# A change to a kernel

A Trainium2 kernel in raw Bass. Each change is traced through the code before it is run; then its result is given, and at the end why.

## The inputs

From the reference program:

~~~python
kernel_name = 'mk_gnn_resnorm_d2_gnn_r8_d2e7c8'
~~~

The reference program's inputs, by name, type and shape:

~~~text
x: float32 [6250, 64]
src: int32 [206250]
dst: int32 [206250]
edge_attr_64: float32 [206250, 64]
L0_gnn_W_l1: float32 [64, 128]
L0_gnn_b_l1: float32 [128]
L0_gnn_W_r1: float32 [64, 128]
L0_gnn_W_l2: float32 [128, 128]
L0_gnn_b_l2: float32 [128]
L0_gnn_W_r2: float32 [128, 128]
L0_gnn_W_out: float32 [128, 64]
L0_gnn_b_out: float32 [64]
L1_gnn_u: float32 [256, 64]
L1_gnn_W1a: float32 [128, 64]
L1_gnn_b1a: float32 [64]
L1_gnn_W1b: float32 [64, 64]
L1_gnn_b1b: float32 [64]
L1_gnn_W2a: float32 [192, 64]
L1_gnn_b2a: float32 [64]
L1_gnn_W2b: float32 [64, 64]
L1_gnn_b2b: float32 [64]
~~~

## The kernel

This version passes the check below. Parts that the changes do not touch are left out, as marked.

~~~python
from contextlib import ExitStack
import math
import concourse.bass as bass
from concourse import mybir
F32 = mybir.dt.float32
BF16 = mybir.dt.bfloat16
FP16 = mybir.dt.float16
I32 = mybir.dt.int32
I16 = mybir.dt.int16
ALU = mybir.AluOpType
ACT = mybir.ActivationFunctionType
AX_X = mybir.AxisListType.X
P = 128
N = 6250
E = 206250
F = 64
H = 128
EPS = 1e-5
ALPHA = 1.6732632423543772848170429916717
SCALE = 1.0507009873554804934193349852946
LN_ALPHA = math.log(ALPHA)
SRC_BLOCKS = -(-N // P)
GROUP = 8
CODES = SRC_BLOCKS * GROUP
CHUNKS = 3
ROW = 32
WROWS = CHUNKS * P // ROW
EPP = 51 * ROW
TROWS = P * EPP // ROW
NO_NODE = 20000
SB_GROUPS = 56
SBN = SB_GROUPS * GROUP
NSB = 14
PAIRS = NSB // 2
BODIES = 7
BG = SB_GROUPS // BODIES
BH = SRC_BLOCKS // BODIES
SLOTS = 4
CH = 112
NCH = SBN // CH
NPAD = NSB * SBN
EG = 1024
EJ = EG // P
NEG = -(-E // EG)
ETAIL = E - (NEG - 1) * EG
WIN = 64
GN = 250
GE = 1250
assert N % GN == 0 and E % GE == 0
assert NPAD >= N and SRC_BLOCKS == BODIES * BH and NCH * CH == SBN
def build(nc, x, src, dst, edge_attr, Wl1, bl1, Wr1, Wl2, bl2, Wr2, Wout, bout,
          u, W1a, b1a, W1b, b1b, W2a, b2a, W2b, b2b, out, PH=9):
    def dram(name, shape, dt):
        return nc.dram_tensor(name, shape, dt, kind="Internal").ap()
# ... lines 55 to 60 left out
    with ExitStack() as ctx:
        def sb(name, shape, dt):
            return ctx.enter_context(nc.sbuf_tensor(name, shape, dt))
        def sem(name):
            return ctx.enter_context(nc.semaphore(name))
        def bank(name, shape, dt=F32):
            return ctx.enter_context(nc.psum_tensor(name, shape, dt))
# ... lines 68 to 87 left out
        x2all = ar2[0:CH, 0:NSB * NCH * F].rearrange("p (m c f) -> p m c f", c=NCH, f=F)
        q2all = ar2[0:CH, NSB * NCH * F:2 * NSB * NCH * F].rearrange("p (m c f) -> p m c f", c=NCH, f=F)
# ... lines 90 to 102 left out
        ident = sb("ident", [P, P], F32)
        zrow = sb("zrow", [P, 512], BF16)
        aggS = sb("aggS", [P, 2, SBN], F32)
        agg3S = sb("agg3S", [F + 1, 2, SBN], F32)
# ... lines 107 to 114 left out
        inv = sb("inv", [CH, NSB, NCH], F32)
# ... lines 116 to 127 left out
        W1bs, W2am, W2au, W2bs = (sb(n, [F, F], F32) for n in ("W1bs", "W2am", "W2au", "W2bs"))
        b1as, b2as, b2bs = (sb(n, [CH, F], F32) for n in ("b1as", "b2as", "b2bs"))
# ... lines 130 to 133 left out
        Wc = sb("Wc", [F + 1, F], F32)
        c2 = sb("c2", [CH, F], F32)
        ln_alpha = sb("ln_alpha", [P, 1], F32)
        eps_t = sb("eps_t", [P, 1], F32)
# ... lines 138 to 142 left out
        def over(at, n, dt):
            return A_raw[:, at // 2:(at + n * 4) // 2].bitcast(dt)
# ... lines 145 to 157 left out
        at = [0]
        def edge_buf(n, parts=P):
            w = A_raw[0:parts, 2 * at[0]:2 * (at[0] + n)].bitcast(F32)
            at[0] += n
            return w
        NB = 3
        acc = edge_buf(N + WIN, F + 1)
        attr, gath, attrT = ([edge_buf(EJ * F)] for _ in range(3))
        zs, ex, rl = (edge_buf(EJ * F) for _ in range(3))
        msg = [edge_buf(EJ * (F + 1)).rearrange("p (j f) -> p j f", j=EJ)]
        attr += [edge_buf(EJ * F) for _ in range(NB - 1)]
        gath += [edge_buf(EJ * F) for _ in range(NB - 1)]
        attrT += [edge_buf(EJ * F) for _ in range(NB - 1)]
        msg += [edge_buf(EJ * (F + 1)).rearrange("p (j f) -> p j f", j=EJ) for _ in range(NB - 1)]
        hot = [edge_buf(EJ * WIN).rearrange("p (j n) -> p j n", j=EJ) for _ in range(NB)]
        accS = [edge_buf(SBN, F + 1)]
        dst_row = edge_buf(EG, 1).bitcast(I32)
        assert at[0] * 4 <= 4 * SRC_BLOCKS * SBN
        in_window = zs.bitcast(mybir.dt.uint8)[:, 0:NEG * EJ]
        f16 = over(36 * EPP + 8 * SRC_BLOCKS * F, TROWS // P, I32).bitcast(I16)[:, 0:TROWS // P]
        hw = 3 * SRC_BLOCKS * H // 2
        h1m = [ar1[0:CH, hw + i * NCH * H:hw + (i + 1) * NCH * H].rearrange("p (c f) -> p c f", f=H) for i in range(2)]
        g2S = aggS[:, 0, :]
        h2T = aggS[:, 1, :]
        x2T = agg3S[0:F, 0, :]
        hTs = xTs
        yv = sb("yv", [CH, NCH, F], F32)
        yd = sb("yd", [CH, NCH, F], F32)
        x2c = ar1[0:CH, hw + 2 * NCH * H:hw + 2 * NCH * H + NCH * F].rearrange("p (c f) -> p c f", f=F)
        pc = iota_i[0:CH, 0:NCH * F].bitcast(F32).rearrange("p (c f) -> p c f", f=F)
        st = sb("st", [CH, 4, NCH], F32)
        hr = iota_i[0:CH, :].bitcast(F32).rearrange("p (c f) -> p c f", f=H)
        zero_c = sb("zero_c", [CH, NCH], F32)
        src_cur = [sb(f"src_cur{i}", [P, EJ], I32) for i in range(NB)]
        ex4, rl4, yv4, zm4, msg4 = (b[0:CH, 0:NCH * F] for b in (ex, rl, gath[0], gath[1], gath[2]))
        cnt_ps = [bank(f"cnt_ps{i}", [P, 512]) for i in range(2)]
        agg_ps = bank("agg_ps", [P, 512])
        agg3_ps = bank("agg3_ps", [P, 512])
        u_ps = bank("u_ps", [P, 512])
        v_ps = bank("v_ps", [P, 512])
        t_ps = bank("t_ps", [P, 512])
        t2_ps = bank("t2_ps", [P, 512])
# ... lines 200 to 219 left out
        pool_dep, idx_made, zm_made = sem("pool_dep"), sem("idx_made"), sem("zm_made")
# ... lines 221 to 238 left out
        wt_turned, wt_moved, wts_ready, wts_made = sem("wt_turned"), sem("wt_moved"), sem("wts_ready"), sem("wts_made")
        attr_in = [sem(f"attr_in{i}") for i in range(3)]
        gath_in = [sem(f"gath_in{i}") for i in range(3)]
        (attr_turned, attr_moved, z_ready, z_made, selu_act, hot_made, msg_made, seg_ready, acc_added) = (sem(n) for n in (
            "attr_turned", "attr_moved", "z_ready", "z_made", "selu_act", "hot_made", "msg_made", "seg_ready",
            "acc_added"))
        (accS_moved, m_ready, dve4, zq_made, selu4, msg4_made, msg4_turned, msg4_moved, y_ready, var4, std4, row_made,
         row_stored) = (sem(n) for n in (
            "accS_moved", "m_ready", "dve4", "zq_made", "selu4", "msg4_made", "msg4_turned", "msg4_moved", "y_ready",
            "var4", "std4", "row_made", "row_stored"))
        block = ctx.enter_context(nc.Block())
        full = E // EPP
        tail = E - full * EPP
        whole = N // P
        def Asb(half):
            return A_sb[:, half, :].rearrange("p (b n) -> p b n", n=SBN)
        def by_node(t, m):
            return t[bass.ds(m * SBN, SBN), :].rearrange("(c q) f -> q c f", q=CH)
        LAST = (NSB - 1) * SBN
        LCH = (N - LAST) // CH
        LREST = N - LAST - LCH * CH
        def general_begins(eng):
            eng.wait_ge(p_stored, 16 * NSB)
            eng.wait_ge(x2_kept, NSB)
            eng.wait_ge(x2_moved, NSB)
            eng.wait_ge(pq_ready, NSB)
            eng.wait_ge(edges_in, 96)
        def general_ends(eng):
            eng.wait_ge(p_stored, 2 * 16 * NSB)
            eng.wait_ge(x2_kept, 2 * NSB)
            eng.wait_ge(x2_moved, 2 * NSB)
            eng.wait_ge(pq_ready, 2 * NSB)
        def edges_end(eng):
            eng.wait_ge(acc_added, NEG)
            eng.wait_ge(seg_ready, NEG)
            eng.wait_ge(selu_act, 2 * NEG)
        @block.sync
        def _(sp):
# ... lines 277 to 295 left out
            for to, frm in ((Wl2s, Wl2), (Wr2s, Wr2), (Wouts, Wout), (bl2s, bl2.partition_broadcast(CH)),
# ... lines 297 to 300 left out
                            (u0, u[0:1, :].rearrange("a f -> f a"))):
                sp.dma_start(to if isinstance(to, bass.AP) else to[:, :], frm).then_inc(w2_in, 16)
            sp.wait_ge(pads_set, 4)
            for half in range(2):
                sp.dma_start(Wedge[half * F:(half + 1) * F, half * F:(half + 1) * F], W1a[F:2 * F, :]).then_inc(w2_in, 16)
            def store_h(m, half):
                sp.wait_ge(h_split, m + 1)
                sp.dma_start(by_node(h1_d, m), hs[:, :, :]).then_inc(h_stored, 16)
                for part in range(3):
                    sp.dma_start(by_node(hp_d[part], m), hpart[:, part, :, :]).then_inc(h_stored, 16)
            def superblock(s, half, layer):
                if layer:
                    if not isinstance(s, int):
                        sp.wait_ge(xT_ready, s - 3)
                    sp.dma_start(xm[:, half, :, :], by_node(x, s - 2)).then_inc(xm_in[half], 16)
                sp.wait_ge(counts_moved, (s + 1) * SB_GROUPS + 2)
                sp.dma_start(A_d[bass.ds(s, 1), :, :].rearrange("a p n -> (a p) n"), A_sb[:, half, :]).then_inc(A_stored[half], 16)
                if layer:
                    store_h(s - 2, half)
# ... lines 320 to 329 left out
            def last_rows(rows, done):
                sp.dma_start(rows[:, 0:LCH, :], x[LAST:LAST + LCH * CH, :].rearrange("(c q) f -> q c f", q=CH)).then_inc(done, 16)
                sp.dma_start(rows[0:LREST, LCH, :], x[LAST + LCH * CH:N, :]).then_inc(done, 16)
# ... lines 333 to 354 left out
            def load_hx(m, half):
                sp.dma_start(h1m[half][:, :, :], by_node(h1_d, m)).then_inc(hx_in[half], 16)
                sp.dma_start(xm[:, half, :, :], by_node(x, m)).then_inc(hx_in[half], 16)
            load_hx(0, 0)
            def superblock2(s, half):
                sp.wait_ge(agg2_ready, s)
                if not (isinstance(s, int) and s == NSB - 1):
                    sp.dma_start(A_sb[:, 1 - half, :], A_d[bass.ds(s + 1, 1), :, :].rearrange("a p n -> (a p) n")).then_inc(A_in[1 - half], 16)
                    sp.wait_ge(x2_ready, s + 1)
                    load_hx(s, half)
                else:
                    sp.wait_ge(x2_ready, NSB)
                    sp.dma_start(h1m[1][:, :, :], by_node(h1_d, NSB - 1)).then_inc(hx_in[1], 16)
                    last_rows(xm[:, 1], hx_in[1])
                sp.wait_ge(p_ready, s)
                sp.dma_start(by_node(p_d, s - 1), pc[:, :, :]).then_inc(p_stored, 16)
# ... lines 371 to 376 left out
            def general_sums(table_d, width, i):
                sp.wait_ge(g_set, 2 * i + 2)
                with nc.allow_non_contiguous_dma(reason="turns the rows of nodes"):
                    with sp.Fori(0, N // GN) as c:
                        sp.dma_start(featT[0:width, bass.ds(c * GN, GN)], table_d[bass.ds(c * GN, GN), :].rearrange("n f -> f n")).then_inc(feat_in, 16)
                        sp.wait_ge(feat_in, c * 16 + 16 * (i * (N // GN) + 1))
                        sp.sem_inc(sp_at, 1)
                with sp.Fori(0, E // GE) as c:
                    sp.wait_ge(chunk_added, c + (i * (E // GE) + 1))
                    sp.sem_inc(sp_at, 1)
                    for a, frm in enumerate((src, dst)):
                        sp.dma_start(ends[0:1, a, :], frm[bass.ds(c * GE, GE)].rearrange("(a e) -> a e", a=1)).then_inc(ends_in, 16)
            def general_layer1(m):
                if isinstance(m, int):
                    last_rows(xm[:, 0], gl_in)
                else:
                    sp.dma_start(xm[:, 0], by_node(x, m)).then_inc(gl_in, 32)
                sp.wait_ge(h_ready, m + (NSB + 1))
                sp.dma_start(by_node(h1_d, m), hs[:, :, :]).then_inc(h_stored, 64)
            def general_layer2(m):
                sp.dma_start(h1m[0], by_node(h1_d, m)).then_inc(gl_in, 16)
                if isinstance(m, int):
                    last_rows(xm[:, 0], gl_in)
                else:
                    sp.dma_start(xm[:, 0], by_node(x, m)).then_inc(gl_in, 32)
                sp.wait_ge(p_ready, m + (NSB + 1))
                sp.dma_start(by_node(p_d, m), pc).then_inc(p_stored, 16)
                sp.wait_ge(p_stored, m * 16 + 16 * (NSB + 1))
                sp.sem_inc(sp_at, 1)
# ... lines 406 to 420 left out
            def load_attr(g, k):
                sp.dma_start(attr[k], edge_attr[bass.ds(g * EG, EG), :].rearrange("(p j) f -> p (j f)", p=P)).then_inc(attr_in[k], 16)
# ... lines 423 to 440 left out
                    sp.dma_start(dst_row, dst[bass.ds(g * EG, EG)].rearrange("(a e) -> a e", a=1)).then_inc(ge_in, 16)
                sp.wait_ge(ge_zero, 2)
                sp.dma_start(attr[0][0:ETAIL // EJ, :], edge_attr[te:te + ETAIL // EJ * EJ, :].rearrange("(p j) f -> p (j f)", j=EJ)).then_inc(ge_in, 16)
                sp.dma_start(attr[0][ETAIL // EJ:ETAIL // EJ + 1, 0:ETAIL % EJ * F], edge_attr[te + ETAIL // EJ * EJ:E, :].rearrange("(p j) f -> p (j f)", p=1)).then_inc(ge_in, 16)
                sp.dma_start(dst_row[:, 0:ETAIL], dst[te:E].rearrange("(a e) -> a e", a=1)).then_inc(ge_in, 16)
                sp.wait_ge(ge_added, NEG + 1)
            with sp.Fori(0, NSB - 1) as m:
                sp.wait_ge(row_made, m + 1)
                sp.dma_start(by_node(out, m), yv[:, :, :]).then_inc(row_stored, 16)
            sp.wait_ge(row_made, NSB)
            sp.dma_start(out[LAST:LAST + LCH * CH, :].rearrange("(c q) f -> q c f", q=CH), yv[:, 0:LCH, :]).then_inc(row_stored, 16)
            sp.dma_start(out[LAST + LCH * CH:N, :], yv[0:LREST, LCH, :]).then_inc(row_stored, 16)
            sp.wait_ge(row_stored, 16 * (NSB + 1))
        @block.gpsimd
        def _(pool):
            pool.memset(src_i, 0).then_inc(pads_set, 1)
            pool.memset(dst_i, NO_NODE).then_inc(pads_set, 1)
            pool.memset(x_rows, 0.0).then_inc(pads_set, 1)
            pool.memset(Wedge[:, :], 0.0).then_inc(pads_set, 1)
            pool.iota(iota_i[:, :], [[1, 512]], 0, 0).then_inc(iota_set, 1)
            pool.memset(ident[:, :], 0.0).then_inc(iota_set, 1)
            pool.memset(zrow[:, :], 0.0).then_inc(iota_set, 1)
            pool.memset(X3[:, :, F:F + 1], 1.0).then_inc(iota_set, 1)
# ... lines 464 to 472 left out
            pool.memset(ln_alpha[:, :], LN_ALPHA).then_inc(ones_set, 1)
            pool.memset(eps_t[:, :], EPS).then_inc(ones_set, 1)
            pool.memset(ones_r[:, :], 1.0).then_inc(ones_set, 1)
            pool.memset(ones_c[:, :], 1.0).then_inc(ones_set, 1)
            pool.wait_ge(table_out, 16)
            def gather_windows(n):
                pool.wait_ge(rows_ready, n + 1)
                pool.sem_inc(pool_at, 1)
                for j in range(WROWS):
                    pool.indirect_dma_start(
                        out=win[:, j, :], out_offset=None, in_=table,
                        in_offset=bass.IndirectOffsetOnAxis(ap=rows12[:, 0, j:j + 1], axis=0)).then_inc(win_in, 16)
            def split_h(m):
                pool.wait_ge(h_ready, m + 1)
# ... lines 487 to 545 left out
            def gather(g, k):
                for j in range(EJ):
                    pool.indirect_dma_start(
                        out=gath[k][:, j * F:(j + 1) * F], out_offset=None, in_=p_d,
                        in_offset=bass.IndirectOffsetOnAxis(ap=src_cur[k][:, j:j + 1], axis=0)).then_inc(gath_in[k], 16)
# ... lines 551 to 567 left out
                def general_gather(g):
                    pool.wait_ge(ge_idx, g + 1)
                    pool.sem_inc(pool_at, 1)
                    for j in range(EJ):
                        pool.indirect_dma_start(
                            out=gath[0][:, j * F:(j + 1) * F], out_offset=None, in_=p_d,
                            in_offset=bass.IndirectOffsetOnAxis(ap=src_cur[0][:, j:j + 1], axis=0)).then_inc(ge_rows, 16)
# ... lines 575 to 581 left out
        def _(act):
# ... lines 583 to 587 left out
            def move_windows(n):
                act.wait_ge(win_turned, n + 1)
                act.sem_inc(act_at, 1)
                cols = bass.ds(n * P, P)
                act.activation(laneT[:, cols, :], t_ps[:, 0:CHUNKS * P].rearrange("p (k g) -> p g k", g=P), ACT.Copy).then_inc(win_moved, 1)
                act.activation(codeT[:, cols, :], t2_ps[:, 0:CHUNKS * P].rearrange("p (k g) -> p g k", g=P), ACT.Relu).then_inc(win_moved, 1)
            def move_xT(m):
                act.wait_ge(xT_ready, m + 1)
                act.activation(xTs[0:F, :], t_ps[0:F, 0:SBN], ACT.Copy).then_inc(xT_moved, 1)
            def move_agg(s, half):
                act.wait_ge(agg_ready, s + 1)
                act.activation(aggS[:, half, :], agg_ps[:, 0:SBN], ACT.Copy).then_inc(agg_moved, 1)
                act.activation(agg3S[:, half, :], agg3_ps[0:F + 1, 0:SBN], ACT.Copy).then_inc(agg_moved, 1)
# ... lines 601 to 617 left out
            def pair_of(pair):
                act.wait_ge(A_stored[0], pair * 16)
                act.sem_inc(act_at, 1)
                superblock(pair * 2, 0)
                move_windows(pair + 1)
                act.wait_ge(A_stored[1], pair * 16)
                act.sem_inc(act_at, 1)
                superblock(pair * 2 + 1, 1)
# ... lines 626 to 632 left out
            def layer2(m, s=None):
                act.wait_ge(hT_turned, m + 1)
                act.activation(hTs[:, :], t_ps[:, 0:SBN], ACT.Copy).then_inc(hT_moved, 1)
                act.wait_ge(h2_turned, m + 1)
                act.activation(h2T, t2_ps[:, 0:SBN], ACT.Copy).then_inc(h2_moved, 1)
                act.wait_ge(var_ready, m + 1)
                act.activation(st[:, 3, :], st[:, 2, :], ACT.Sqrt, bias=eps_t[0:CH, 0:1], scale=1.0 / F).then_inc(std_ready, 1)
                act.wait_ge(x2_turned, m + 1)
                act.activation(x2T, cnt_ps[1][0:F, 0:SBN], ACT.Copy).then_inc(x2_moved, 1)
                if s is not None:
                    move_agg2(s)
            def move_agg2(s):
                act.wait_ge(agg2_ready, s + 1)
                act.activation(g2S, agg_ps[:, 0:SBN], ACT.Copy).then_inc(agg2_moved, 1)
# ... lines 647 to 652 left out
            with act.If_ne(act.to_reg(left), 0):
                general_begins(act)
                act.wait_ge(sums_done, 1)
                with act.Fori(0, NSB) as m:
                    act.wait_ge(h_ready, m + NSB)
                    act.sem_inc(act_at, 1)
                    act.activation(agg3S[:, 0, :], sumT[0:F + 1, bass.ds(m * SBN, SBN)], ACT.Copy).then_inc(agg_moved, 2)
                    move_xT(m + NSB)
                act.wait_ge(sums_done, 2)
                with act.Fori(0, NSB) as m:
                    act.wait_ge(u2_ready, m + NSB)
                    act.sem_inc(act_at, 1)
                    act.activation(g2S, sumT[:, bass.ds(m * SBN, SBN)], ACT.Copy).then_inc(agg2_moved, 1)
                    layer2(m + NSB)
                general_ends(act)
            def indices(g, k):
                act.activation(src_cur[k][:, :], src_e[:, bass.ds(g, 1), :].rearrange("p a j -> p (a j)"), ACT.Copy).then_inc(idx_made, 1)
            def edge_group(g, k, ahead=True):
                act.wait_ge(attr_turned, g + 1)
                act.activation(attrT[k], t_ps[:, 0:EJ * F], ACT.Copy).then_inc(attr_moved, 1)
                act.wait_ge(z_made, g + 1)
                act.activation(ex, zs, ACT.Exp, bias=ln_alpha[:, 0:1]).then_inc(selu_act, 1)
                act.activation(rl, zs, ACT.Relu).then_inc(selu_act, 1)
                if ahead:
                    indices(g + NB, k)
# ... lines 678 to 689 left out
            with act.If_ne(act.to_reg(left), 0):
                edges_end(act)
                with act.Fori(0, NEG) as g:
                    act.wait_ge(ge_added, g + 1)
                    act.sem_inc(act_at, 1)
                    act.activation(src_cur[0][:, :], src_e[:, bass.ds(g, 1), :].rearrange("p a j -> p (a j)"), ACT.Copy).then_inc(ge_idx, 1)
                    act.wait_ge(ge_turned, g + 1)
                    act.activation(attrT[0], t_ps[:, 0:EJ * F], ACT.Copy).then_inc(ge_moved, 1)
                    act.wait_ge(ge_zs, g + 1)
                    act.activation(ex, zs, ACT.Exp, bias=ln_alpha[:, 0:1]).then_inc(ge_selu, 1)
                    act.activation(rl, zs, ACT.Relu).then_inc(ge_selu, 1)
                act.wait_ge(ge_added, NEG + 1)
            act.wait_ge(acc_added, NEG)
            def copy_sums(m, half):
                act.activation(accS[half], acc[:, bass.ds(m * SBN, SBN)], ACT.Copy).then_inc(accS_moved, 1)
            def first_half(m):
                act.wait_ge(zq_made, m + 1)
                act.activation(ex4, yv4, ACT.Exp, bias=ln_alpha[0:CH, 0:1]).then_inc(selu4, 1)
                act.activation(rl4, yv4, ACT.Relu).then_inc(selu4, 1)
            def second_half(m):
                act.wait_ge(msg4_turned, m + 1)
                act.activation(x2T, t_ps[0:F, 0:SBN], ACT.Copy).then_inc(msg4_moved, 1)
                act.wait_ge(var4, m + 1)
                act.activation(st[:, 3, :], st[:, 2, :], ACT.Sqrt, bias=eps_t[0:CH, 0:1], scale=1.0 / F).then_inc(std4, 1)
            copy_sums(0, 0)
            first_half(0)
            with act.Fori(0, NSB - 1) as m:
                act.wait_ge(m_ready, m + 1)
                act.sem_inc(act_at, 1)
                copy_sums(m + 1, 0)
                act.wait_ge(msg4_turned, m + 1)
                act.activation(x2T, t_ps[0:F, 0:SBN], ACT.Copy).then_inc(msg4_moved, 1)
                first_half(m + 1)
                act.wait_ge(var4, m + 1)
                act.activation(st[:, 3, :], st[:, 2, :], ACT.Sqrt, bias=eps_t[0:CH, 0:1], scale=1.0 / F).then_inc(std4, 1)
            second_half(NSB - 1)
        @block.tensor
        def _(pe):
            pe.sem_inc(groups_summed, SLOTS)
            pe.sem_inc(counts_moved, 2)
            pe.wait_ge(iota_set, 9)
            def turn_windows(n):
                pe.wait_ge(rel_ready, (n + 1) * 2)
                if not isinstance(n, int) or n > 0:
                    pe.wait_ge(win_moved, n * 2)
                for k in range(CHUNKS):
                    pe.transpose(t_ps[:, k * P:(k + 1) * P], rel[:, 0, k * P:(k + 1) * P], ident[:, :])
                for k in range(CHUNKS):
                    ins = pe.transpose(t2_ps[:, k * P:(k + 1) * P], rel[:, 1, k * P:(k + 1) * P], ident[:, :])
                ins.then_inc(win_turned, 1)
            def open_agg(s):
                if not isinstance(s, int) or s > 0:
                    pe.wait_ge(agg_moved, s * 2)
                pe.matmul(agg_ps[:, 0:SBN], zrow[:, 0:P], zrow[:, 0:SBN], start=True, stop=False, skip_group_check=True)
                pe.matmul(agg3_ps[:, 0:SBN], zrow[:, 0:P], zrow[:, 0:SBN], start=True, stop=False, skip_group_check=True)
# ... lines 745 to 769 left out
            def superblock(s, half, build=True, mult=True, with_layer=True):
# ... lines 771 to 774 left out
                with pe.Fori(0, BODIES) as b:
                    for k in range(BG):
                        if build:
                            G = (s * BODIES + b) * BG + (k + 1)
# ... lines 779 to 894 left out
            pe.wait_ge(base_made, 1)
            pe.matmul(t2_ps[:, 0:NEG], ones_r[:, :], base_f[:, :], start=True, stop=True).then_inc(bases_ready, 1)
            pe.wait_ge(chkB_made, 3)
            pe.matmul(t2_ps[0:1, 0:1], chk[:, 7:8], ones_c[:, :], start=True, stop=True).then_inc(chkB_sum, 1)
            def edge_group(g, k, z_ps, s_ps, first=False):
                if isinstance(g, int):
                    pe.wait_ge(attr_in[k], 16 * (g // NB + 1) + (16 if g == NEG - 1 else 0))
                else:
                    pe.wait_ge(attr_in[k], g_round * 16 + 16)
                if not first:
                    pe.wait_ge(attr_moved, g)
                for c in range(EJ // 2):
                    ins = pe.transpose(t_ps[:, c * P:(c + 1) * P], attr[k][:, c * P:(c + 1) * P], ident[:, :])
                ins.then_inc(attr_turned, 1)
                pe.wait_ge(attr_moved, g + 1)
                for c in range(EJ // 2):
                    ins = pe.matmul(z_ps[:, c * P:(c + 1) * P], attrT[k][:, c * P:(c + 1) * P], Wedge[:, :], start=True, stop=True)
                ins.then_inc(z_ready, 1)
                pe.wait_ge(msg_made, g + 1)
                for j in range(EJ):
                    ins = pe.matmul(s_ps[0:F + 1, 0:WIN], msg[k][:, j, :], hot[k][:, j, :], start=(j == 0), stop=(j == EJ - 1))
                ins.then_inc(seg_ready, 1)
# ... lines 917 to 941 left out
                with pe.Fori(0, NEG - 1) as g:
                    general_messages(g, g * 32 + 32)
                general_messages(NEG - 1, NEG * 32 + 16)
                pe.wait_ge(ge_added, NEG + 1)
            chunks = [slice(c * CH, (c + 1) * CH) for c in range(NCH)]
            pe.wait_ge(acc_added, NEG)
            def sums_times(m):
                pe.wait_ge(accS_moved, m + 1)
                for c in range(NCH):
                    ins = pe.matmul(u_ps[0:CH, c * F:(c + 1) * F], accS[0][:, chunks[c]], Wc[:, :], start=True, stop=True)
                ins.then_inc(m_ready, 1)
            def turn_msg(m):
                pe.wait_ge(msg4_made, m + 1)
                pe.sem_inc(pe_at, 1)
                for c in range(NCH):
                    ins = pe.transpose(t_ps[0:F, chunks[c]], msg4[:, c * F:(c + 1) * F], ident[0:CH, 0:CH])
                ins.then_inc(msg4_turned, 1)
            def last_product(m):
                pe.wait_ge(msg4_moved, m + 1)
                for c in range(NCH):
                    ins = pe.matmul(v_ps[0:CH, c * F:(c + 1) * F], x2T[:, chunks[c]], W2bs[:, :], start=True, stop=True)
                ins.then_inc(y_ready, 1)
            sums_times(0)
            with pe.Fori(0, NSB - 1) as m:
                turn_msg(m)
                sums_times(m + 1)
                last_product(m)
            turn_msg(NSB - 1)
            last_product(NSB - 1)
        @block.vector
        def _(dve):
            n0 = [0]
            def step(ins):
                n0[0] += 1
                ins.then_inc(dve0, 1)
                dve.wait_ge(dve0, n0[0])
# ... lines 978 to 988 left out
            r3 = lambda ap: ap.rearrange("p (r c) -> p r c", c=ROW)
            dve.scalar_tensor_tensor(comb[:, :, ROW:2 * ROW], r3(blk_i), float(GROUP), r3(code_a), ALU.mult, ALU.add).then_inc(dve0, 1)
            dve.tensor_copy(comb[:, :, 0:ROW], r3(lane_i)).then_inc(dve0, 1)
            n0[0] += 2
            dve.wait_ge(dve0, n0[0])
            dve.sem_inc(table_made, 1)
            def find_windows(n, first=False):
                dve.tensor_scalar(junk, firsts, thr[:, bass.ds(n, 1)], None, ALU.is_lt, ALU.add,
                                  accum_out=below[:, bass.ds(n, 1)]).then_inc(win_dve, 1)
                dve.wait_ge(win_dve, n * 3 + 1)
                dve.tensor_scalar(start[:, bass.ds(n, 1)], below[:, bass.ds(n, 1)], -1.0, 0.0, ALU.add, ALU.max).then_inc(win_dve, 1)
                dve.wait_ge(win_dve, n * 3 + 2)
                if not first:
                    dve.wait_ge(win_in, n * (16 * WROWS))
                dve.tensor_scalar(rows12[:, 0, :], iota_w[:, 0:WROWS], start[:, bass.ds(n, 1)], None, ALU.add).then_inc(rows_ready, 1)
            def rel_windows(n):
                dve.wait_ge(win_in, (n + 1) * (16 * WROWS))
                dve.tensor_scalar(start[:, bass.ds(n, 1)], code0[:, bass.ds(n, 1)], float(CODES), -1.0, ALU.mult, ALU.add).then_inc(win_dve, 1)
                dve.wait_ge(win_dve, n * 3 + 3)
                r4 = rel.rearrange("p a (r c) -> p a r c", c=ROW)
                dve.tensor_scalar(r4[:, 0], win[:, :, 0:ROW], 1.0, None, ALU.add).then_inc(rel_ready, 1)
                dve.tensor_scalar(r4[:, 1], win[:, :, ROW:2 * ROW], start[:, bass.ds(n, 1)], 2040.0, ALU.subtract, ALU.min).then_inc(rel_ready, 1)
            def superblock(s, with_layer=True):
                with dve.Fori(0, BODIES) as b:
                    for k in range(BG):
                        g = s * SB_GROUPS + b * BG + k
                        dve.wait_ge(groups_summed, g + 1)
                        dve.tensor_tensor(lane_hot[:, k % SLOTS], iota_code[:, 0:P, :],
                                          laneT[:, bass.ds(g, 1), :].to_broadcast([P, P, CHUNKS]), ALU.is_equal)
                        dve.tensor_tensor(code_hot[:, k % SLOTS], iota_code[:, :, :],
                                          codeT[:, bass.ds(g, 1), :].to_broadcast([P, CODES, CHUNKS]), ALU.is_equal).then_inc(hot_ready, 1)
                if with_layer:
                    layer(s - 2)
            def grid(ap, f):
                return ap[0:CH, 0:NCH * f].rearrange("p (c f) -> p c f", f=f)
            def wide(ap, f):
                return ap.unsqueeze(2).to_broadcast([CH, NCH, f])
            def every(ap, f):
                return ap.unsqueeze(1).to_broadcast([CH, NCH, f])
            def layer(m, at=None):
                i = [0]
                def link(ins):
                    i[0] += 1
                    ins.then_inc(layer_dve, 1)
                    dve.wait_ge(layer_dve, m * 6 + i[0])
# ... lines 1034 to 1073 left out
            def inverses(i):
                dve.tensor_scalar(inv[:, :, :], cnt_all[:, :, :], 1.0, None, ALU.max).then_inc(inv_made, 1)
                dve.wait_ge(inv_made, 2 * i + 1)
                dve.reciprocal(inv[:, :, :], inv[:, :, :]).then_inc(inv_made, 1)
                dve.wait_ge(inv_made, 2 * i + 2)
# ... lines 1079 to 1092 left out
            def normalise(link, to, var, std, m):
                link(dve.tensor_reduce(st[:, 0, :], yv[:, :, :], AX_X, ALU.add))
                link(dve.tensor_scalar(st[:, 1, :], st[:, 0, :], -1.0 / F, None, ALU.mult))
                link(dve.tensor_tensor(yd[:, :, :], yv[:, :, :], wide(st[:, 1, :], F), ALU.add))
                link(dve.tensor_tensor(yv[:, :, :], yd[:, :, :], yd[:, :, :], ALU.mult))
                dve.tensor_reduce(st[:, 2, :], yv[:, :, :], AX_X, ALU.add).then_inc(var, 1)
                dve.wait_ge(std, m + 1)
                link(dve.reciprocal(st[:, 0, :], st[:, 3, :]))
# ... lines 1101 to 1103 left out
                def link(ins):
                    i[0] += 1
                    ins.then_inc(dve2, 1)
                    dve.wait_ge(dve2, m * 11 + i[0])
# ... lines 1108 to 1129 left out
            with dve.Fori(0, PAIRS - 1) as j:
# ... lines 1131 to 1133 left out
                layer2(j * 2 + 2, 0)
            dve.wait_ge(hx_in[1], 32 * PAIRS + 16)
            layer2(NSB - 1, 1)
            def general_sums(rows, i):
# ... lines 1138 to 1168 left out
            dve.wait_ge(bases_ready, 1)
            dve.tensor_tensor(drel, dst_e, t2_ps[:, 0:NEG].unsqueeze(2).to_broadcast([P, NEG, EJ]), ALU.subtract).then_inc(drel_made, 1)
            dve.wait_ge(drel_made, 1)
            flat = drel.rearrange("p g j -> p (g j)")
            dve.tensor_scalar(in_window, flat, 0.0, None, ALU.is_ge, ALU.add, accum_out=chk[:, 5:6]).then_inc(chkB_made, 1)
            dve.wait_ge(chkB_made, 1)
            dve.tensor_scalar(in_window, flat, float(WIN), None, ALU.is_ge, ALU.add, accum_out=chk[:, 6:7]).then_inc(chkB_made, 1)
            dve.wait_ge(chkB_made, 2)
            dve.tensor_tensor(chk[:, 7:8], chk[:, 5:6], chk[:, 6:7], ALU.subtract).then_inc(chkB_made, 1)
            dve.wait_ge(chkB_sum, 1)
            dve.tensor_scalar(flag_i[0:1, 1:2], t2_ps[0:1, 0:1], float(E), None, ALU.not_equal).then_inc(flagB, 1)
            dve.wait_ge(acc_zero, 1 + NB)
            def edge_group(g, k, z_ps, last=None, r=None, first=False):
                dve.wait_ge(gath_in[k], (g // NB + 1) * (16 * EJ) if isinstance(g, int) else r * (16 * EJ) + 16 * EJ)
                dve.wait_ge(z_ready, g + 1)
                if not first:
                    dve.wait_ge(selu_act, g * 2)
                dve.tensor_tensor(zs, z_ps[:, 0:EJ * F], gath[k], ALU.add).then_inc(z_made, 1)
                if not first:
                    dve.wait_ge(seg_ready, g)
                dve.tensor_tensor(hot[k], iota_w[:, :].unsqueeze(1).to_broadcast([P, EJ, WIN]),
                                  drel[:, bass.ds(g, 1), :].rearrange("p a j -> p (a j)").unsqueeze(2).to_broadcast([P, EJ, WIN]),
                                  ALU.is_equal).then_inc(hot_made, 1)
                if last is not None:
                    last()
                dve.wait_ge(selu_act, g * 2 + 2)
                e3, r3 = (b.rearrange("p (j f) -> p j f", f=F) for b in (ex, rl))
                dve.scalar_tensor_tensor(msg[k][:, :, 0:F], e3, ALPHA, r3, ALU.min, ALU.add).then_inc(msg_made, 1)
            def add_sums(g, s_ps, first=False):
                dve.wait_ge(seg_ready, g + 1)
                if not first:
                    dve.wait_ge(acc_added, g)
                base = dve.value_load(base_i[0:1, bass.ds(g, 1)], min_val=0, max_val=N - 1)
                win_acc = acc[:, bass.ds(base, WIN)]
                dve.tensor_tensor(win_acc, win_acc, s_ps[0:F + 1, 0:WIN], ALU.add).then_inc(acc_added, 1)
# ... lines 1204 to 1214 left out
            with dve.If_ne(dve.to_reg(left), 0):
# ... lines 1216 to 1218 left out
                def general_edges(g, arrived):
                    dve.wait_ge(ge_rows, g * 16 * EJ + 16 * EJ)
                    dve.wait_ge(ge_z, g + 1)
                    dve.tensor_tensor(zs, cnt_ps[0][:, 0:EJ * F], gath[0], ALU.add).then_inc(ge_zs, 1)
                    dve.wait_ge(ge_selu, g * 2 + 2)
                    e3, r3 = (b.rearrange("p (j f) -> p j f", f=F) for b in (ex, rl))
                    dve.scalar_tensor_tensor(msg[0][:, :, 0:F], e3, ALPHA, r3, ALU.min, ALU.add).then_inc(ge_msg, 1)
                    dve.wait_ge(ge_msgT, g + 1)
                    dve.wait_ge(ge_in, arrived)
                    dve.sem_inc(dve_at, 1)
                    with dve.Fori(0, P) as e:
                        for j in range(EJ):
                            to = dve.value_load(dst_row[0:1, bass.ds(e * EJ + j, 1)], min_val=0, max_val=N + WIN - 1)
                            dve.tensor_tensor(acc[:, bass.ds(to, 1)], acc[:, bass.ds(to, 1)],
                                              (u_ps, v_ps)[j // 4][0:F + 1, bass.ds(e + (j % 4) * P, 1)], ALU.add).then_inc(ge_col, 1)
                            dve.wait_ge(ge_col, g * EG + (e * EJ + (j + 1)))
                            dve.sem_inc(dve_at, 1)
                    dve.sem_inc(ge_added, 1)
                with dve.Fori(0, NEG - 1) as g:
                    general_edges(g, g * 32 + 32)
                general_edges(NEG - 1, NEG * 32 + 16)
            def link4(m, i):
                def link(ins):
                    i[0] += 1
                    ins.then_inc(dve4, 1)
                    dve.wait_ge(dve4, m * 7 + i[0])
                return link
            def first_half(m):
                dve.wait_ge(m_ready, m + 1)
                dve.sem_inc(dve_at, 1)
                dve.tensor_tensor(zm4.rearrange("p (c f) -> p c f", f=F), grid(u_ps, F), wide(inv[:, bass.ds(m, 1), :].rearrange("p a c -> p (a c)"), F), ALU.mult).then_inc(zm_made, 1)
                dve.wait_ge(zm_made, m + 1)
                dve.tensor_tensor(yv4.rearrange("p (c f) -> p c f", f=F), zm4.rearrange("p (c f) -> p c f", f=F), q2all[:, bass.ds(m, 1), :, :].rearrange("p a c f -> p (a c) f"), ALU.add).then_inc(zq_made, 1)
            def make_msg(m):
                dve.wait_ge(selu4, m * 2 + 2)
                dve.scalar_tensor_tensor(msg4, ex4, ALPHA, rl4, ALU.min, ALU.add).then_inc(msg4_made, 1)
            def second_half(m):
                link = link4(m, [0])
                dve.wait_ge(y_ready, m + 1)
                link(dve.tensor_tensor(yd[:, :, :], grid(v_ps, F), every(b2bs[:, :], F), ALU.add))
                if not isinstance(m, int) or m > 0:
                    dve.wait_ge(row_stored, m * 16)
                link(dve.tensor_tensor(yv[:, :, :], yd[:, :, :], x2all[:, bass.ds(m, 1), :, :].rearrange("p a c f -> p (a c) f"), ALU.add))
                normalise(link, None, var4, std4, m)
                dve.tensor_tensor(yv[:, :, :], yd[:, :, :], wide(st[:, 0, :], F), ALU.mult).then_inc(row_made, 1)
            first_half(0)
            make_msg(0)
            with dve.Fori(0, NSB - 1) as m:
                first_half(m + 1)
                second_half(m)
                make_msg(m + 1)
            second_half(NSB - 1)
_INS = ['x', 'src', 'dst', 'edge_attr_64', 'L0_gnn_W_l1', 'L0_gnn_b_l1', 'L0_gnn_W_r1', 'L0_gnn_W_l2', 'L0_gnn_b_l2',
        'L0_gnn_W_r2', 'L0_gnn_W_out', 'L0_gnn_b_out', 'L1_gnn_u', 'L1_gnn_W1a', 'L1_gnn_b1a', 'L1_gnn_W1b',
        'L1_gnn_b1b', 'L1_gnn_W2a', 'L1_gnn_b2a', 'L1_gnn_W2b', 'L1_gnn_b2b']
def kernel(**inputs):
    import numpy as _np
    import concourse.bacc as _bacc
# ... lines 1277 to 1280 left out
    for name in _INS:
        a = _np.ascontiguousarray(inputs[name])
        arrays[f"in_{name}_dram"] = a
        args.append(nc.dram_tensor(f"in_{name}_dram", a.shape, _mybir.dt.from_np(a.dtype), kind="ExternalInput").ap())
    out = nc.dram_tensor("out_0_dram", (N, F), F32, kind="ExternalOutput").ap()
# ... lines 1286 to 1289 left out
~~~

## The check

Each version is built for the chip and then run in the instruction-level simulator with its race detector on. The run must end, and the outputs must be finite and agree with the reference within bounds. A version can fail by a data race, a semaphore race, a deadlock, NaN or inf, wrong values, a read of memory that it has not written, or a refusal by the build. The simulator fills memory that was never written with NaN and refuses most reads of bytes that still belong to an earlier tile.

## Change 1, to the kernel above

~~~diff
--- before.py
+++ after.py
@@ -170,7 +170,7 @@
         attrT += [edge_buf(EJ * F) for _ in range(NB - 1)]
         msg += [edge_buf(EJ * (F + 1)).rearrange("p (j f) -> p j f", j=EJ) for _ in range(NB - 1)]
         hot = [edge_buf(EJ * WIN).rearrange("p (j n) -> p j n", j=EJ) for _ in range(NB)]
-        accS = [edge_buf(SBN, F + 1)]
+        accS = edge_buf(2 * SBN, F + 1)
         dst_row = edge_buf(EG, 1).bitcast(I32)
         assert at[0] * 4 <= 4 * SRC_BLOCKS * SBN
         in_window = zs.bitcast(mybir.dt.uint8)[:, 0:NEG * EJ]
@@ -189,7 +189,11 @@
         hr = iota_i[0:CH, :].bitcast(F32).rearrange("p (c f) -> p c f", f=H)
         zero_c = sb("zero_c", [CH, NCH], F32)
         src_cur = [sb(f"src_cur{i}", [P, EJ], I32) for i in range(NB)]
-        ex4, rl4, yv4, zm4, msg4 = (b[0:CH, 0:NCH * F] for b in (ex, rl, gath[0], gath[1], gath[2]))
+        ex4, rl4, yv4, zm4, msg4 = (b[0:CH, 0:2 * NCH * F] for b in (ex, rl, gath[0], gath[1], gath[2]))
+        msgT4 = agg3S[0:F, :, :].rearrange("p a n -> p (a n)")
+        y_all = x2all.rearrange("p m c f -> p (m c) f")
+        sq_all = q2all.rearrange("p m c f -> p (m c) f")
+        st4 = hot[0].rearrange("p j n -> p (j n)")[0:CH, 0:3 * NSB * NCH].rearrange("p (a m) -> p a m", a=3)
         cnt_ps = [bank(f"cnt_ps{i}", [P, 512]) for i in range(2)]
         agg_ps = bank("agg_ps", [P, 512])
         agg3_ps = bank("agg3_ps", [P, 512])
@@ -242,9 +246,10 @@
         (attr_turned, attr_moved, z_ready, z_made, selu_act, hot_made, msg_made, seg_ready, acc_added) = (sem(n) for n in (
             "attr_turned", "attr_moved", "z_ready", "z_made", "selu_act", "hot_made", "msg_made", "seg_ready",
             "acc_added"))
-        (accS_moved, m_ready, dve4, zq_made, selu4, msg4_made, msg4_turned, msg4_moved, y_ready, var4, std4, row_made,
+        centred4, squared4, y_kept = sem("centred4"), sem("squared4"), sem("y_kept")
+        (accS_moved, m_ready, zq_made, selu4, msg4_made, msg4_turned, msg4_moved, y_ready, var4, std4, row_made,
          row_stored) = (sem(n) for n in (
-            "accS_moved", "m_ready", "dve4", "zq_made", "selu4", "msg4_made", "msg4_turned", "msg4_moved", "y_ready",
+            "accS_moved", "m_ready", "zq_made", "selu4", "msg4_made", "msg4_turned", "msg4_moved", "y_ready",
             "var4", "std4", "row_made", "row_stored"))
         block = ctx.enter_context(nc.Block())
         full = E // EPP
@@ -257,6 +262,8 @@
         LAST = (NSB - 1) * SBN
         LCH = (N - LAST) // CH
         LREST = N - LAST - LCH * CH
+        HALF4 = NSB * NCH // 2
+        HALVES4 = (slice(0, HALF4), slice(HALF4, NSB * NCH))
         def general_begins(eng):
             eng.wait_ge(p_stored, 16 * NSB)
             eng.wait_ge(x2_kept, NSB)
@@ -444,13 +451,12 @@
                 sp.dma_start(attr[0][ETAIL // EJ:ETAIL // EJ + 1, 0:ETAIL % EJ * F], edge_attr[te + ETAIL // EJ * EJ:E, :].rearrange("(p j) f -> p (j f)", p=1)).then_inc(ge_in, 16)
                 sp.dma_start(dst_row[:, 0:ETAIL], dst[te:E].rearrange("(a e) -> a e", a=1)).then_inc(ge_in, 16)
                 sp.wait_ge(ge_added, NEG + 1)
-            with sp.Fori(0, NSB - 1) as m:
-                sp.wait_ge(row_made, m + 1)
-                sp.dma_start(by_node(out, m), yv[:, :, :]).then_inc(row_stored, 16)
-            sp.wait_ge(row_made, NSB)
-            sp.dma_start(out[LAST:LAST + LCH * CH, :].rearrange("(c q) f -> q c f", q=CH), yv[:, 0:LCH, :]).then_inc(row_stored, 16)
-            sp.dma_start(out[LAST + LCH * CH:N, :], yv[0:LREST, LCH, :]).then_inc(row_stored, 16)
-            sp.wait_ge(row_stored, 16 * (NSB + 1))
+            sp.wait_ge(row_made, 1)
+            sp.dma_start(out[0:HALF4 * CH, :].rearrange("(a q) f -> q a f", q=CH), y_all[:, 0:HALF4, :]).then_inc(row_stored, 16)
+            sp.wait_ge(row_made, 2)
+            sp.dma_start(out[HALF4 * CH:N // CH * CH, :].rearrange("(a q) f -> q a f", q=CH), y_all[:, HALF4:N // CH, :]).then_inc(row_stored, 16)
+            sp.dma_start(out[N // CH * CH:N, :], y_all[0:N % CH, N // CH, :]).then_inc(row_stored, 16)
+            sp.wait_ge(row_stored, 48)
         @block.gpsimd
         def _(pool):
             pool.memset(src_i, 0).then_inc(pads_set, 1)
@@ -700,29 +706,31 @@
                     act.activation(rl, zs, ACT.Relu).then_inc(ge_selu, 1)
                 act.wait_ge(ge_added, NEG + 1)
             act.wait_ge(acc_added, NEG)
-            def copy_sums(m, half):
-                act.activation(accS[half], acc[:, bass.ds(m * SBN, SBN)], ACT.Copy).then_inc(accS_moved, 1)
-            def first_half(m):
-                act.wait_ge(zq_made, m + 1)
+            def copy_sums(j):
+                act.activation(accS, acc[:, bass.ds(j * (2 * SBN), 2 * SBN)], ACT.Copy).then_inc(accS_moved, 1)
+            def first_half(j):
+                act.wait_ge(zq_made, j + 1)
                 act.activation(ex4, yv4, ACT.Exp, bias=ln_alpha[0:CH, 0:1]).then_inc(selu4, 1)
                 act.activation(rl4, yv4, ACT.Relu).then_inc(selu4, 1)
-            def second_half(m):
-                act.wait_ge(msg4_turned, m + 1)
-                act.activation(x2T, t_ps[0:F, 0:SBN], ACT.Copy).then_inc(msg4_moved, 1)
-                act.wait_ge(var4, m + 1)
-                act.activation(st[:, 3, :], st[:, 2, :], ACT.Sqrt, bias=eps_t[0:CH, 0:1], scale=1.0 / F).then_inc(std4, 1)
-            copy_sums(0, 0)
+            def move_msg(j):
+                act.wait_ge(msg4_turned, j + 1)
+                act.activation(msgT4[:, 0:SBN], t_ps[0:F, 0:SBN], ACT.Copy).then_inc(msg4_moved, 1)
+                act.activation(msgT4[:, SBN:2 * SBN], t2_ps[0:F, 0:SBN], ACT.Copy).then_inc(msg4_moved, 1)
+            copy_sums(0)
             first_half(0)
-            with act.Fori(0, NSB - 1) as m:
-                act.wait_ge(m_ready, m + 1)
+            with act.Fori(0, PAIRS - 1) as j:
+                act.wait_ge(m_ready, j + 1)
                 act.sem_inc(act_at, 1)
-                copy_sums(m + 1, 0)
-                act.wait_ge(msg4_turned, m + 1)
-                act.activation(x2T, t_ps[0:F, 0:SBN], ACT.Copy).then_inc(msg4_moved, 1)
-                first_half(m + 1)
-                act.wait_ge(var4, m + 1)
-                act.activation(st[:, 3, :], st[:, 2, :], ACT.Sqrt, bias=eps_t[0:CH, 0:1], scale=1.0 / F).then_inc(std4, 1)
-            second_half(NSB - 1)
+                copy_sums(j + 1)
+                move_msg(j)
+                first_half(j + 1)
+            move_msg(PAIRS - 1)
+            for i, a in enumerate(HALVES4):
+                act.wait_ge(centred4, i + 1)
+                act.activation(sq_all[:, a, :], y_all[:, a, :], ACT.Square).then_inc(squared4, 1)
+            for i, a in enumerate(HALVES4):
+                act.wait_ge(var4, i + 1)
+                act.activation(st4[:, 2, a], st4[:, 1, a], ACT.Sqrt, bias=eps_t[0:CH, 0:1], scale=1.0 / F).then_inc(std4, 1)
         @block.tensor
         def _(pe):
             pe.sem_inc(groups_summed, SLOTS)
@@ -945,29 +953,29 @@
                 pe.wait_ge(ge_added, NEG + 1)
             chunks = [slice(c * CH, (c + 1) * CH) for c in range(NCH)]
             pe.wait_ge(acc_added, NEG)
-            def sums_times(m):
-                pe.wait_ge(accS_moved, m + 1)
-                for c in range(NCH):
-                    ins = pe.matmul(u_ps[0:CH, c * F:(c + 1) * F], accS[0][:, chunks[c]], Wc[:, :], start=True, stop=True)
+            def sums_times(j):
+                pe.wait_ge(accS_moved, j + 1)
+                for c in range(2 * NCH):
+                    ins = pe.matmul(u_ps[0:CH, c * F:(c + 1) * F], accS[:, c * CH:(c + 1) * CH], Wc[:, :], start=True, stop=True)
                 ins.then_inc(m_ready, 1)
-            def turn_msg(m):
-                pe.wait_ge(msg4_made, m + 1)
+            def turn_msg(j):
+                pe.wait_ge(msg4_made, j + 1)
                 pe.sem_inc(pe_at, 1)
-                for c in range(NCH):
-                    ins = pe.transpose(t_ps[0:F, chunks[c]], msg4[:, c * F:(c + 1) * F], ident[0:CH, 0:CH])
+                for c in range(2 * NCH):
+                    ins = pe.transpose((t_ps, t2_ps)[c // NCH][0:F, chunks[c % NCH]], msg4[:, c * F:(c + 1) * F], ident[0:CH, 0:CH])
                 ins.then_inc(msg4_turned, 1)
-            def last_product(m):
-                pe.wait_ge(msg4_moved, m + 1)
-                for c in range(NCH):
-                    ins = pe.matmul(v_ps[0:CH, c * F:(c + 1) * F], x2T[:, chunks[c]], W2bs[:, :], start=True, stop=True)
+            def last_product(j):
+                pe.wait_ge(msg4_moved, j * 2 + 2)
+                for c in range(2 * NCH):
+                    ins = pe.matmul(v_ps[0:CH, c * F:(c + 1) * F], msgT4[:, c * CH:(c + 1) * CH], W2bs[:, :], start=True, stop=True)
                 ins.then_inc(y_ready, 1)
             sums_times(0)
-            with pe.Fori(0, NSB - 1) as m:
-                turn_msg(m)
-                sums_times(m + 1)
-                last_product(m)
-            turn_msg(NSB - 1)
-            last_product(NSB - 1)
+            with pe.Fori(0, PAIRS - 1) as j:
+                turn_msg(j)
+                sums_times(j + 1)
+                last_product(j)
+            turn_msg(PAIRS - 1)
+            last_product(PAIRS - 1)
         @block.vector
         def _(dve):
             n0 = [0]
@@ -1178,6 +1186,8 @@
             dve.wait_ge(chkB_sum, 1)
             dve.tensor_scalar(flag_i[0:1, 1:2], t2_ps[0:1, 0:1], float(E), None, ALU.not_equal).then_inc(flagB, 1)
             dve.wait_ge(acc_zero, 1 + NB)
+            dve.wait_ge(x2_kept, NSB)
+            step(dve.tensor_tensor(y_all, y_all, b2bs[:, :].unsqueeze(1).to_broadcast([CH, NSB * NCH, F]), ALU.add))
             def edge_group(g, k, z_ps, last=None, r=None, first=False):
                 dve.wait_ge(gath_in[k], (g // NB + 1) * (16 * EJ) if isinstance(g, int) else r * (16 * EJ) + 16 * EJ)
                 dve.wait_ge(z_ready, g + 1)
@@ -1237,37 +1247,45 @@
                 with dve.Fori(0, NEG - 1) as g:
                     general_edges(g, g * 32 + 32)
                 general_edges(NEG - 1, NEG * 32 + 16)
-            def link4(m, i):
-                def link(ins):
-                    i[0] += 1
-                    ins.then_inc(dve4, 1)
-                    dve.wait_ge(dve4, m * 7 + i[0])
-                return link
-            def first_half(m):
-                dve.wait_ge(m_ready, m + 1)
+            def pair4(ap):
+                return ap.rearrange("p (c f) -> p c f", f=F)
+            def chunks4(ap, j):
+                return ap[:, bass.ds(j * (2 * NCH), 2 * NCH), :]
+            def first_half(j):
+                dve.wait_ge(m_ready, j + 1)
                 dve.sem_inc(dve_at, 1)
-                dve.tensor_tensor(zm4.rearrange("p (c f) -> p c f", f=F), grid(u_ps, F), wide(inv[:, bass.ds(m, 1), :].rearrange("p a c -> p (a c)"), F), ALU.mult).then_inc(zm_made, 1)
-                dve.wait_ge(zm_made, m + 1)
-                dve.tensor_tensor(yv4.rearrange("p (c f) -> p c f", f=F), zm4.rearrange("p (c f) -> p c f", f=F), q2all[:, bass.ds(m, 1), :, :].rearrange("p a c f -> p (a c) f"), ALU.add).then_inc(zq_made, 1)
-            def make_msg(m):
-                dve.wait_ge(selu4, m * 2 + 2)
+                inv2 = inv[:, bass.ds(j * 2, 2), :].rearrange("p a c -> p (a c)").unsqueeze(2).to_broadcast([CH, 2 * NCH, F])
+                dve.tensor_tensor(pair4(zm4), pair4(u_ps[0:CH, :]), inv2, ALU.mult).then_inc(zm_made, 1)
+                dve.wait_ge(zm_made, j + 1)
+                dve.tensor_tensor(pair4(yv4), pair4(zm4), chunks4(sq_all, j), ALU.add).then_inc(zq_made, 1)
+            def make_msg(j):
+                dve.wait_ge(selu4, j * 2 + 2)
                 dve.scalar_tensor_tensor(msg4, ex4, ALPHA, rl4, ALU.min, ALU.add).then_inc(msg4_made, 1)
-            def second_half(m):
-                link = link4(m, [0])
-                dve.wait_ge(y_ready, m + 1)
-                link(dve.tensor_tensor(yd[:, :, :], grid(v_ps, F), every(b2bs[:, :], F), ALU.add))
-                if not isinstance(m, int) or m > 0:
-                    dve.wait_ge(row_stored, m * 16)
-                link(dve.tensor_tensor(yv[:, :, :], yd[:, :, :], x2all[:, bass.ds(m, 1), :, :].rearrange("p a c f -> p (a c) f"), ALU.add))
-                normalise(link, None, var4, std4, m)
-                dve.tensor_tensor(yv[:, :, :], yd[:, :, :], wide(st[:, 0, :], F), ALU.mult).then_inc(row_made, 1)
+            def second_half(j):
+                dve.wait_ge(y_ready, j + 1)
+                dve.tensor_tensor(chunks4(y_all, j), pair4(v_ps[0:CH, :]), chunks4(y_all, j), ALU.add).then_inc(y_kept, 1)
             first_half(0)
             make_msg(0)
-            with dve.Fori(0, NSB - 1) as m:
-                first_half(m + 1)
-                second_half(m)
-                make_msg(m + 1)
-            second_half(NSB - 1)
+            with dve.Fori(0, PAIRS - 1) as j:
+                first_half(j + 1)
+                second_half(j)
+                make_msg(j + 1)
+            second_half(PAIRS - 1)
+            dve.wait_ge(y_kept, PAIRS)
+            def wide4(ap):
+                return ap.unsqueeze(2).to_broadcast([CH, HALF4, F])
+            for i, a in enumerate(HALVES4):
+                step(dve.tensor_reduce(st4[:, 0, a], y_all[:, a, :], AX_X, ALU.add))
+                step(dve.tensor_scalar(st4[:, 1, a], st4[:, 0, a], -1.0 / F, None, ALU.mult))
+                dve.tensor_tensor(y_all[:, a, :], y_all[:, a, :], wide4(st4[:, 1, a]), ALU.add).then_inc(centred4, 1)
+            for i, a in enumerate(HALVES4):
+                dve.wait_ge(centred4, i + 1)
+                dve.wait_ge(squared4, i + 1)
+                dve.tensor_reduce(st4[:, 1, a], sq_all[:, a, :], AX_X, ALU.add).then_inc(var4, 1)
+            for i, a in enumerate(HALVES4):
+                dve.wait_ge(std4, i + 1)
+                step(dve.reciprocal(st4[:, 0, a], st4[:, 2, a]))
+                dve.tensor_tensor(y_all[:, a, :], y_all[:, a, :], wide4(st4[:, 0, a]), ALU.mult).then_inc(row_made, 1)
 _INS = ['x', 'src', 'dst', 'edge_attr_64', 'L0_gnn_W_l1', 'L0_gnn_b_l1', 'L0_gnn_W_r1', 'L0_gnn_W_l2', 'L0_gnn_b_l2',
         'L0_gnn_W_r2', 'L0_gnn_W_out', 'L0_gnn_b_out', 'L1_gnn_u', 'L1_gnn_W1a', 'L1_gnn_b1a', 'L1_gnn_W1b',
         'L1_gnn_b1b', 'L1_gnn_W2a', 'L1_gnn_b2a', 'L1_gnn_W2b', 'L1_gnn_b2b']
~~~

### Trace

1. The diff, in order.
- `accS` becomes one buffer [65, 896] instead of a list of one [65, 448]; `dst_row` shifts by 448 words.
- `ex4, rl4, yv4, zm4, msg4` widen to 512; new views are `msgT4` on `agg3S`, `y_all` on `x2all`, `sq_all` on `q2all`, `st4` on `hot[0]`.
- Semaphores `centred4, squared4, y_kept` appear and `dve4` goes; `HALF4`, `HALVES4` are added.
- SP stores three pieces of `y_all`; the 13-trip loop goes.
- ACT works by pair, moves two banks, then does two Squares and two Sqrts.
- PE uses 8 chunks per product; transposes go to `t_ps` and `t2_ps`.
- DVE adds `b2bs` into `y_all` before the edges, runs pairs, then normalises two halves.

2. Sizes. SBN=448, NSB=14, NCH=4, CH=112, PAIRS=7, so NSB*NCH=56 and HALF4=28. `edge_buf` words: 6314 + 1536 + 1536 + 520 + 3072 + 1040 + 1536 + 896 + 1024 = 17474. The assert allows 49*448 = 21952, so the shift fits. The gathered and zs buffers have EJ*F = 512 words, exactly 2*NCH*F. `agg3S[0:F]` flattens to 896. `st4` needs 168 of hot's 512 words. `copy_sums(6)` reads acc columns 5376 to 6272 of 6314. All views are in bounds.

3. PE shapes. `accS[:, c*CH:(c+1)*CH]` is [65,112] against Wc [65,64], and c=7 ends at output column 512, one 2 KiB bank. Each matmul has start=True; the Trainium skill's PSUM page says this clears bits over the bank, not data. Nothing accumulates across chunks, so columns already written keep their values. The transposes put 448 columns in each of two banks.

4. Does t2_ps still belong to someone when `turn_msg(0)` writes it? Its printed late users are the bases product and the chkB sum, read by DVE up to `flagB`. `turn_msg(0)` waits for `msg4_made`, which DVE increments far later in its FIFO. Printed readers are finished.

5. Pair loop, liveness. j=0: ACT copies pair 0, PE raises m_ready to 1, DVE raises zq_made to 1, ACT raises selu4 to 2, and DVE raises msg4_made to 1. In the loop ACT passes m_ready 1, copies pair 1 (accS_moved 2), then waits for msg4_turned 1, which PE gives from `turn_msg(0)`. PE then does `sums_times(1)` on accS_moved 2 and `last_product(0)` on msg4_moved 2. DVE `first_half(1)` has m_ready 2, `second_half(0)` has y_ready 1, `make_msg(1)` wants selu4 4, given after zq_made 2. At j=3 the counts are m_ready 4, msg4_moved 8, selu4 10 in the same pattern. At the end, `move_msg(6)` needs msg4_turned 7, `last_product(6)` msg4_moved 14, and `second_half(6)` y_ready 7. No cycle arises.

6. Can a pair overwrite bytes still being read?
- accS: `copy_sums(j+1)` follows m_ready j+1.
- u_ps: `sums_times(j+1)` follows `turn_msg(j)`, hence msg4_made j+1, hence DVE's read in `first_half(j)`.
- v_ps: `second_half(j)` no longer waits after its read. `last_product(j+1)` still depends on msg4_moved 2j+4, from `turn_msg(j+1)`, from `make_msg(j+1)`, which stands after that read in DVE's queue. The PSUM page calls that queue strict FIFO, and the skill says engine-attached increments fire on completion.
- t_ps and t2_ps: `turn_msg(j+1)` follows `last_product(j)`'s wait for both moves, 2j+2.
- msgT4: `move_msg(j+1)` needs msg4_turned j+2, and MATMULs complete in program order after `last_product(j)`.
- msg4: `make_msg(j+1)` waits selu4 2j+4, after ACT's `move_msg(j)` saw msg4_turned j+1.
- yv4 and ex4/rl4: `make_msg(j)`'s wait for selu4 precedes `first_half(j+1)`, and ACT waits zq_made j+2 before rewriting ex4.

7. The early bias add. `dve.wait_ge(x2_kept, NSB)` precedes it, so the 14 keeps are complete. b2bs comes by the w2_in loads; the DVE wait on them lies in left-out code, so it is not guessed at. Is x2all read by someone after the add? The printed lines read it only in the tail, now as y_all. If the general path rewrites x2all, `general_ends` waits 2*NSB; where DVE calls it is left out. `step` waits for completion, so `second_half` reads finished bytes. The `n0` count stays consistent unless a left-out branch calls `step` conditionally; unseen.

8. Who writes y_all and sq_all first? The old tail read x2all and q2all for every m at all CH partitions, the padded last chunk included, so those are written. `sq_all` as Square's target: DVE's last read is in `first_half(6)`, before zq_made 7, which ACT has waited on. centred4 follows too.

9. st4 on hot[0]. PE's reads end by seg_ready NEG, awaited by DVE's `add_sums`. ACT writes st4[:,2] only after var4. Half 0: reduce to st4[0], scaled into st4[1], each under `step`; the subtraction reads st4[1] and raises centred4. The later reduce overwrites st4[1] after waiting centred4 and squared4. The reciprocal overwrites st4[0] after its old reader was awaited. Order is sound.

10. y_all in the tail. `wait_ge(y_kept, 7)` precedes the reductions. Square reads half i after centred4 i+1; the final multiply follows squared4 i+1 and std4 i+1. Does half 1's centring disturb half 0's Square? The slices 0:28 and 28:56 are disjoint. The variance is sum of squares over F plus EPS under Sqrt, the same formula as before.

11. Stores. Row m*448+c*112+q equals (4m+c)*112+q, which matches `(a q) f -> q a f`. Pieces: 0 to 3136 from chunks 0:28, 3136 to 6160 from 28:55, and 90 rows from chunk 55. The SP waits row_made 1 then 2; three DMAs give 48. The dtype of ar2 is left out; a plain SP copy needs F32 there, and the removed DVE add would not show it.

12. Operands. DVE instructions take at most one PSUM input, GpSimd gains none, and all operands start at partition 0. In-place adds use identical access patterns.

13. Forecast: it passes. The riskiest new access is `second_half`'s v_ps read against the next `last_product`; it closes through `make_msg(j+1)`'s `then_inc(msg4_made, 1)` behind it in DVE's queue. Remaining doubt lies with the left-out dtype of ar2 and the step count.

Verdict before the run: it passes the check (chance of passing: 86 in 100).

### Result

The version passed the check.

## Why change 1 passed

A near version was refused by the build:

~~~text
AssertionError: ran out of SBUF while allocating tensor st4 (dt.float32[112, 3, 56]); need 672B, have 640B (base=228704, top=229344)
  line 1304, in kernel: build(nc, *args, out)
  line 196, in build: st4 = sb("st4", [CH, 3, NSB * NCH], F32)
  line 63, in sb: return ctx.enter_context(nc.sbuf_tensor(name, shape, dt))
~~~

From that version to this one:

~~~diff
--- before.py
+++ after.py
@@ -194,5 +194,5 @@
         y_all = x2all.rearrange("p m c f -> p (m c) f")
         sq_all = q2all.rearrange("p m c f -> p (m c) f")
-        st4 = sb("st4", [CH, 3, NSB * NCH], F32)
+        st4 = hot[0].rearrange("p j n -> p (j n)")[0:CH, 0:3 * NSB * NCH].rearrange("p (a m) -> p a m", a=3)
         cnt_ps = [bank(f"cnt_ps{i}", [P, 512]) for i in range(2)]
         agg_ps = bank("agg_ps", [P, 512])
@@ -1269,6 +1269,6 @@
             with dve.Fori(0, PAIRS - 1) as j:
                 first_half(j + 1)
+                second_half(j)
                 make_msg(j + 1)
-                second_half(j)
             second_half(PAIRS - 1)
             dve.wait_ge(y_kept, PAIRS)
~~~

The place where this change could most easily have broken is space for the statistics of all 56 chunks. The line that keeps it right is `st4 = hot[0].rearrange("p j n -> p (j n)")[0:CH, 0:3 * NSB * NCH]...`. It allocates nothing.

The near version had `st4 = sb("st4", [CH, 3, NSB * NCH], F32)` instead. Its message says "need 672B, have 640B". Three rows of 56 four-byte words are 672 bytes per partition, so a separate tensor was 32 bytes too large. The rule is the allocator's limit, and it comes from the message.

The view needs 168 of the 512 words in `hot[0]`, so it fits. It is safe in time as well. PE reads `hot` up to the increment of `seg_ready`, and DVE's `add_sums` waits for that count before the tail writes `st4`. DVE's own writes to `hot` stand before its increment of `msg_made`, and PE waits for that before the matmuls that raise `seg_ready`. Within the tail, `step`, `centred4`, `var4` and `std4` order the three rows.

The other tight place is `v_ps`. `second_half(j)` stands before `make_msg(j + 1)`, whose increment must come before `last_product(j + 1)` can write the bank. The refused build never ran, so its message shows nothing about that order.

On a chip. No chip run of this version is shown, and a pass in the simulator leaves that open.

The trace in hindsight. The forecast was right. Step 2 decided the space question: `st4` takes 168 words of the 512 in `hot[0]`, and the buffers there sum to 17474 of 21952 words. Step 9 closed the reuse in time, and step 6 the banks.



Step 13 named `v_ps` as the riskiest access, while the near run shows that `st4`'s allocation was the tighter place.

Step 7 rested on left-out lines for the arrival of `b2bs` and for the general path, and step 11 for the dtype of `ar2`. The pass settles these for the simulated inputs. A branch that those inputs did not take is not run.

To carry over. When a change widens per-block statistics to all blocks, add up the bytes of any new SBUF tensor. If it is laid over an old buffer instead, check that the old buffer's last reader is awaited before the first new write.
